# A change to a kernel

A Trainium2 kernel in Tile. Each change is traced through the code before it is run; then its result is given, and at the end why.

## The inputs

The reference program's inputs, by name, type and shape:

~~~text
x: float32 [64, 32, 256]
ctx_1024: float32 [64, 257, 256]
mask_Bx1xSxS2_bf0: bool [64, 1, 32, 257]
L0_xattn_q_w: float32 [256, 256]
L0_xattn_q_b: float32 [256]
L0_xattn_k_w: float32 [256, 256]
L0_xattn_k_b: float32 [256]
L0_xattn_v_w: float32 [256, 256]
L0_xattn_v_b: float32 [256]
L0_xattn_o_w: float32 [256, 256]
L0_xattn_o_b: float32 [256]
L0_attn_Wq: float32 [256, 256]
L0_attn_bq: float32 [256]
L0_attn_Wk: float32 [256, 256]
L0_attn_bk: float32 [256]
L0_attn_Wv: float32 [256, 256]
L0_attn_bv: float32 [256]
L0_attn_Wo: float32 [256, 256]
L0_attn_bo: float32 [256]
L0_ffn_weight: float8_e4m3fn [256, 256]
L0_ffn_weight_scale: float32 []
L0_ffn_bias: float32 [256]
L1_xattn_w_q: float32 [256, 256]
L1_xattn_b_q: float32 [256]
L1_xattn_w_k: float32 [256, 256]
L1_xattn_b_k: float32 [256]
L1_xattn_w_v: float32 [256, 256]
L1_xattn_b_v: float32 [256]
L1_xattn_w_o: float32 [256, 256]
L1_xattn_b_o: float32 [256]
L1_attn_gate_w1: float32 [256, 64]
L1_attn_gate_b1: float32 [64]
L1_attn_gate_w2: float32 [64, 32]
L1_attn_gate_b2: float32 [32]
L1_attn_U_w: float32 [256, 32]
L1_attn_V_w: float32 [256, 32]
L1_attn_conv_w: float32 [256, 3]
L1_attn_out_w: float32 [32, 256]
L1_attn_out_b: float32 [256]
L1_ffn_router_w: float32 [256, 8]
L1_ffn_router_b: float32 [8]
L1_ffn_sw1: float32 [256, 512]
L1_ffn_sb1: float32 [512]
L1_ffn_sw2: float32 [512, 256]
L1_ffn_sb2: float32 [256]
L1_ffn_rw1: float32 [8, 256, 512]
L1_ffn_rb1: float32 [8, 512]
L1_ffn_rw2: float32 [8, 512, 256]
L1_ffn_rb2: float32 [8, 256]
~~~

## The kernel

This version passes the check below. Parts that the changes do not touch are left out, as marked.

~~~python
from contextlib import ExitStack
import concourse.bass as bass
import concourse.tile as tile
from concourse import mybir
from concourse._compat import with_exitstack
F32 = mybir.dt.float32
BF16 = mybir.dt.bfloat16
I32 = mybir.dt.int32
U8, I8 = mybir.dt.uint8, mybir.dt.int8
AF = mybir.ActivationFunctionType
ALU = mybir.AluOpType
AX = mybir.AxisListType
PSUM = bass.MemoryType.PSUM
P = 128
D = 256
NB, S, SK = 64, 32, 257
H, DH = 16, 16
NG, NT = 4, 4
GT = NT * P
NE, HID = 8, 512
# ... lines 21 to 30 left out
V_GB1, V_GB2, V_CONV, V_WS = 18, 19, 20, 26
N_VEC = 27
R_XO0, R_AO0, R_FF, R_XO1, R_GO, R_SB2, R_RB = 0, 256, 512, 768, 1024, 1280, 1536
N_ROW = 1544
N_GW1, N_U, N_V, N_RW = 0, 64, 96, 128
N_NARROW = 136
MF = (2 * NB * S) // (2 * P)
MT = MF + NE - 1
MH = 2 * MF + NE - 1
MS = 20
W1_ROW = 2 * HID + 4
T_BEFORE, T_J = 0, 256
T_Q = T_J + MH
T_ROW = T_Q + P
T_TILE = T_ROW + 1
T_SPARE = T_TILE + 32
T_COL = T_SPARE + MH
N_ROUTE = T_COL + MT
@with_exitstack
def perceiver_kernel(ctx: ExitStack, tc: tile.TileContext, a: dict, out: bass.AP):
    nc = tc.nc
    const = ctx.enter_context(tc.tile_pool(name="const", bufs=1))
    wpool = ctx.enter_context(tc.tile_pool(name="weights", bufs=2))
    small = ctx.enter_context(tc.tile_pool(name="small", bufs=3))
    ypool = ctx.enter_context(tc.tile_pool(name="y", bufs=2))
    xs = [const.tile([P, NT, D], F32, tag=f"x{g}", name=f"x{g}") for g in range(NG)]
    x_view = a["x"].rearrange("(g t p) d -> g p t d", g=NG, p=P)
    cst = const.tile([P, N_CONST], F32, tag="cst", name="cst")
    vec = const.tile([P, N_VEC], F32, tag="vec", name="vec")
    w_cur = wpool.tile([P, 4, 2, D], F32, tag="w", name="w_w_l0x")
    rows = const.tile([P, N_ROW], F32, tag="rows", name="rows")
    ident = cst[:, C_ID : C_ID + P]
    keep = cst[:, C_KEEP : C_KEEP + P]
    m2 = cst[:, C_M2 : C_M2 + 2]
    fold = cst[:, C_R : C_R + 32]
    def row(at, n=D):
        return rows[:, at : at + n]
    ident_bf = const.tile([P, P], BF16, tag="identbf", name="ident_bf")
    in_order = [False]
    all_in_order = [False]
    def kept(ins):
        return tc.keep_in_program_order(ins) if in_order[0] else ins
    class InOrder:
        def __init__(self, engine):
            self.engine = engine
        def __getattr__(self, name):
            def issue(*args, **kw):
                ins = getattr(self.engine, name)(*args, **kw)
                return tc.keep_in_program_order(ins) if all_in_order[0] else ins
            return issue
    vector, scalar, gpsimd, sync = (
        InOrder(e) for e in (nc.vector, nc.scalar, nc.gpsimd, nc.sync)
    )
    shared_bank = [None]
    def mm(ps, **args):
# ... lines 86 to 92 stand in the diff
        mv = small.tile([P, n, 2], F32, tag="mv", name="mv")
        for t in range(n):
            vector.bn_stats(st[:, t, :], x[:, t0 + t, :])
        if apart:
            yield
        for t in range(n):
            vector.bn_aggr(mv[:, t, :], st[:, t, :])
        ve = small.tile([P, n], F32, tag="ve", name="ve")
        vector.tensor_scalar(ve, mv[:, :, 1], EPS, None, ALU.add)
        half = small.tile([P, n], I32, tag="half", name="half")
        vector.tensor_scalar(half, ve.bitcast(I32), 1, None, ALU.logical_shift_right)
# ... lines 104 to 109 stand in the diff
            if eng is vector:
                vector.tensor_tensor(sq, r, r, ALU.mult)
                vector.scalar_tensor_tensor(sq, sq, -0.5, ve, ALU.mult, ALU.mult)
                vector.scalar_tensor_tensor(rn, sq, 1.5, r, ALU.add, ALU.mult)
            else:
                gpsimd.tensor_tensor(sq, r, r, ALU.mult)
                gpsimd.tensor_tensor(sq, sq, ve, ALU.mult)
                gpsimd.tensor_scalar(sq, sq, -0.5, 1.5, ALU.mult, ALU.add)
                gpsimd.tensor_tensor(rn, sq, r, ALU.mult)
            r = rn
        if by_act:
            off = small.tile([P, n], F32, tag="off", name="off")
            gpsimd.tensor_scalar(off, mv[:, :, 0], -1.0, 1.0, ALU.mult, ALU.mult)
            gpsimd.tensor_tensor(off, off, r, ALU.mult)
        yield
        if y is None:
            y = ypool.tile([P, n, D], F32, tag="y", name="y")
        for t in range(n):
            if by_act:
                scalar.activation(
                    y[:, t, :],
                    x[:, t0 + t, :],
                    AF.Identity,
                    bias=off[:, t : t + 1],
                    scale=r[:, t : t + 1],
                )
            else:
                vector.tensor_scalar(
                    y[:, t, :],
                    x[:, t0 + t, :],
                    mv[:, t, 0:1],
                    r[:, t : t + 1],
                    ALU.subtract,
                    ALU.mult,
                )
            if t == 1 and n > 2:
                yield
        return y
    def finish(pieces):
        while True:
            try:
                next(pieces)
            except StopIteration as end:
                return end.value
    def ring(pool, *tags):
        count = [0]
        def get(shape, name, dt=F32):
            tag = tags[count[0] % len(tags)]
            count[0] += 1
            return pool.tile(shape, dt, tag=tag, name=name, bufs=1)
        return get
    def either(*tags):
        count = [0]
        def get(shape, name, dt=F32):
            tag = tags[count[0] % len(tags)]
            count[0] += 1
            pool = later_psum[0] if tag in ("b3", "b4") else psum
            return pool.tile(shape, dt, tag=tag, name=name, bufs=1)
        return get
    def transposed(y, bank, yT):
        for pair in range(y.shape[1] // 2):
            ps = bank([P, 2, 2 * P], "psT")
            for c in range(2):
                for i in range(2):
                    turn(
                        ps[:, c, i * P : (i + 1) * P],
                        y[:, 2 * pair + i, c * P : (c + 1) * P],
                        ident,
                    )
            scalar.copy(yT[:, :, pair * 2 * P : (pair + 1) * 2 * P], ps)
        return yT
    def proj(ps, w, rhs):
        for k in range(2):
            mm(ps, lhsT=w(k), rhs=rhs(k), start=(k == 0), stop=(k == 1))
    attention = ExitStack()
    sb = attention.enter_context(tc.tile_pool(name="at", bufs=1))
    psum = attention.enter_context(tc.tile_pool(name="at_p", bufs=1, space=PSUM))
    pair_pool = ExitStack()
    pair_psum = pair_pool.enter_context(tc.tile_pool(name="at_pair", bufs=1, space=PSUM))
    later_psum = []
    vb_places = ("vb0", "vb1", "vb2", "vb3")
    wide = ("f0", "f1", "f2", "f3", "f4", "f5")
    def small_attentions(layers, first_loads, decode, sides, load_layer1, layer1):
        cos, sin = (cst[:, at : at + S] for at in (C_COS, C_SIN))
        cosq, sinq = (cst[:, at : at + S] for at in (C_COSQ, C_SINQ))
        m4r = cst[:, C_M4R : C_M4R + 4]
        NBT = GT // S
        v_rows = nc.dram_tensor("v_rows", (2, NG, GT, D), F32, kind="Internal").ap()
        pa = ring(psum, "b0", "b1", "b2")
        po = ring(psum, "b6", "b7")
        yTs, kvTs = ring(sb, *wide[0:2]), ring(sb, *wide[2:4])
        near_, part_, far_ = (
            ring(sb, "n0", "n1"), ring(sb, "p0", "p1"), ring(sb, "r0", "r1", "r2"),
        )
        sc_, e_, eT_ = ring(sb, "sc0", "sc1"), ring(sb, "e0", "e1", "e2"), ring(sb, "eT0", "eT1")
        qT_, o_, cT_ = ring(sb, "q0", "q1"), ring(sb, "o0", "o1"), ring(sb, "c0", "c1")
        vbs = []
        for i in range(2):
            vbs.append([])
            for half in range(2):
                vb = sb.tile([P, NBT // 2, 4, 4, DH], F32, tag=vb_places[2 * i + half], name="vb")
                vbs[i].append(vb)
        masks = []
        def mask(which):
            at = C_CAUSAL[which]
# ... lines 215 to 228 stand in the diff
            gpsimd.tensor_tensor(xs[g][:, t], xs[g][:, t], row(layer["o_row"]), ALU.add)
        def group(n, kvT):
            layer, g = order[n]
            return dict(layer, n=n, g=g, kvT=kvT)
        def opened(it):
            yT = transposed(it["y"], pa, yTs([P, 2, GT], "yT"))
            it["yT"] = yT
            if not it["from_ctx"]:
                it["kvT"] = yT
        def rotated(it, i, c):
            src, cs, sn = (
                (it["kvT"], cos, sin) if i == 1 else (it["yT"], cosq, sinq)
            )
            place = "kT" if i == 1 else "qT"
            if c == 0:
                it[place] = kT_all if i == 1 else qT_([P, 2, GT], "qT")
            dst = it[place]
            w, v0 = it["w"], it["v0"]
            ps = pa([P, GT], "ps_qk")
            proj(ps, lambda k: w[:, i, k, c * P : (c + 1) * P], lambda k: src[:, k, :])
            def by_place(table):
                return table.rearrange("p (o q) -> p o q", o=1).to_broadcast([P, 16, S])
# ... lines 251 to 257 stand in the diff
            far = far_([P, GT], "far")
# ... lines 259 to 265 stand in the diff
            else:
                vector.scalar_tensor_tensor(
                    by_seq(near), by_seq(ps), bias, by_place(cs), ALU.add, ALU.mult
                )
            return lambda: gpsimd.tensor_tensor(dst[:, c, :], near, far, ALU.add)
        def spread_keys(it, half, c, part):
            if (c, part) == (0, 0):
                it["kb"][half] = sb.tile(
                    [P, 2, NBT // 2, 4, S], F32, tag=f"kb{half}", name="kb"
                )
            kb, kT = it["kb"][half], it["kT"]
            src = kT[:, c, half * D : (half + 1) * D].rearrange("p (b k) -> p b k", k=S)
            for h in range(2 * part, 2 * part + 2):
                mine = m4r[:, h : h + 1]
                if h != 1:
                    scalar.activation(kb[:, c, :, h, :], src, AF.Copy, scale=mine)
                else:
                    gpsimd.tensor_scalar(
                        kb[:, c, :, h, :], src, mine, 1.0, ALU.mult, ALU.mult
                    )
        def values(it, pair):
            if pair == 0:
                it["v"] = sb.tile([P, NT, D], F32, tag=wide[5], name="v")
            v, kvT, w = it["v"], it["kvT"], it["w"]
            ps_v = pa([P, 2, D], "ps_v")
            for i in range(2):
                t = 2 * pair + i
                proj(
                    ps_v[:, i, :],
                    lambda k: kvT[:, k, t * P : (t + 1) * P],
                    lambda k: w[:, 2, k, :],
                )
            scalar.copy(v[:, 2 * pair : 2 * pair + 2, :], ps_v)
            rows_g = v_rows[it["i"], it["g"]]
            sync.dma_start(
                out=rows_g[pair * D : (pair + 1) * D].rearrange("(t p) d -> p t d", p=P),
                in_=v[:, 2 * pair : 2 * pair + 2, :],
            )
        def blocks(it, half):
            vb = vbs[it["n"] % 2]
            it["vb"] = vb
            rows_h = v_rows[it["i"], it["g"]][half * D : (half + 1) * D].rearrange(
                "(b k) d -> k b d", k=S
            )
            for h in range(4):
                sync.dma_start(
                    out=vb[half][S * h : S * (h + 1), :, h].rearrange("k b g e -> k b (g e)"),
                    in_=rows_h[:, :, 64 * h : 64 * (h + 1)],
                )
        def scores(now, t):
            qT, kb = now["qT"], now["kb"][t // 2]
            pair_bank = pair_psum.tile([P, 2, 512], F32, tag="b34", name="pair_bank")
            for half in range(2):
                rows_h = slice(64 * half, 64 * half + 64)
                for b in range(4):
                    mm(
                        pair_bank[b * S : (b + 1) * S, half, 0:D],
                        lhsT=eye[rows_h],
                        rhs=masks[now["i"]][rows_h].rearrange("p h k -> p (h k)"),
# ... lines 325 to 328 left out
            for c in range(2):
                for b in range(4):
                    for half in range(2):
                        rows_h, at = slice(64 * half, 64 * half + 64), t * P + b * S
                        mm(
                            pair_bank[b * S : (b + 1) * S, half, c * P : (c + 1) * P],
# ... lines 335 to 344 left out
            sc = sc_([P, H, S], "sc")
            vector.tensor_tensor(
                sc.rearrange("p (r h) k -> p r h k", r=2),
# ... lines 348 to 352 left out
            scalar.activation(e, sc, AF.Exp)
            return {"now": now, "t": t, "e": e}
# ... lines 355 to 357 left out
            vector.reciprocal(sm, sm)
            tile_s["sm"] = sm
        def turned(tile_s):
            ps_t = psum.tile([P, 4, P], F32, tag="b5", name="ps_t")
            for hg in range(4):
                turn(
                    ps_t[:, hg, :],
                    tile_s["e"][:, 4 * hg : 4 * hg + 4, :].rearrange("p h k -> p (h k)"),
                    ident,
                )
            eT = eT_([P, 4, P], "eT")
            scalar.copy(eT, ps_t)
            tile_s["eT"] = eT
        def context(tile_s):
            t, eT = tile_s["t"], tile_s["eT"]
            vb = tile_s["now"]["vb"][t // 2]
            ps_o = po([P, 4, 4, DH], "ps_o")
            for hg in range(4):
                for b in range(4):
                    mm(
                        ps_o[b * S : (b + 1) * S, hg],
                        lhsT=eT[:, hg, b * S : (b + 1) * S],
                        rhs=vb[:, 4 * (t % 2) + b, :, hg, :],
                        start=True,
                        stop=True,
                        skip_group_check=True,
                    )
            o = o_([P, H, DH], "o")
            vector.tensor_tensor(
                o,
                ps_o.rearrange("p g h e -> p (g h) e"),
                tile_s["sm"][:, :, None].to_broadcast([P, H, DH]),
                ALU.mult,
            )
            tile_s["o"] = o.rearrange("p h e -> p (h e)")
        def by_feature(tile_s):
            v0 = tile_s["now"]["v0"]
            ps_c = po([P, 2, P], "ps_c")
            for c in range(2):
                turn(ps_c[:, c, :], tile_s["o"][:, c * P : (c + 1) * P], ident)
            cT = cT_([P, 2, P], "cT")
            for c in range(2):
                scalar.activation(
                    cT[:, c, :], ps_c[:, c, :], AF.Identity, bias=vec[:, v0 + 4 + c : v0 + 5 + c]
                )
            tile_s["cT"] = cT
        def project(tile_s):
            now, cT = tile_s["now"], tile_s["cT"]
            ps_p = po([P, D], "ps_p")
            proj(ps_p, lambda k: cT[:, k, :], lambda k: now["w"][:, 3, k, :])
            x = xs[now["g"]][:, tile_s["t"], :]
            vector.tensor_tensor(x, ps_p, x, ALU.add)
        order = [(layer, g) for layer in layers for g in range(NG)]
        last = len(order) - 1
        in_order[0] = all_in_order[0] = True
# ... lines 413 to 443 stand in the diff
        for add in adds[2:]:
# ... lines 445 to 456 stand in the diff
                after = coming
# ... lines 458 to 473 stand in the diff
                kb_now = None
                if n <= last:
                    if t < 2:
                        kb_now = (now, 1, t)
# ... lines 478 to 484 stand in the diff
                if kb_now:
                    spread_keys(*kb_now, 0)
                if line[4]:
                    project(line[4])
# ... lines 489 to 505 stand in the diff
                if kb_now:
                    spread_keys(*kb_now, 1)
                if after is None:
# ... lines 509 to 523 stand in the diff
                    later_psum.append(
                        attention.enter_context(tc.tile_pool(name="at_late", bufs=1, space=PSUM))
                    )
                if line[2]:
# ... lines 528 to 536 stand in the diff
                line = [None] + line[:-1]
            now = after
        shared_bank[0] = ring(psum, "b0", "b1")
    w_next = wpool.tile([P, 4, 2, D], F32, tag="w", name="w_w_l0a")
    def first_loads():
        def row_load(at, n=D):
            sync.dma_start(
                out=rows[:, at : at + n], in_=a["rows"][at : at + n].partition_broadcast(P)
            )
        sync.dma_start(out=xs[0], in_=x_view[0])
        sync.dma_start(out=w_cur[:, 1], in_=a["w_l0x"][:, 1])
        yield
        sync.dma_start(out=cst, in_=a["consts"])
        sync.dma_start(out=vec, in_=a["vecs"])
        for i in (0, 2):
# ... lines 552 to 564 stand in the diff
            yield
            for k in range(i, i + 2):
                sync.dma_start(out=w_next[:, k], in_=a["w_l0a"][:, k])
        yield
        row_load(R_SB2, D + NE)
    w8 = sb.tile([P, 2, D], BF16, tag="w8", name="w8")
    raw = sb.tile([P, 2 * D], I8, tag="raw", name="raw")
    def decode_fp8():
        scratch = sb.tile([P, 2 * D], F32, tag="yT", name="scratch")
        bits = scratch.bitcast(I32)
        vector.tensor_copy(bits, raw)
        yield
        vector.tensor_scalar(
            bits, bits, 20, 0x87F00000, ALU.logical_shift_left, ALU.bitwise_and
        )
        yield
        scalar.activation(
            w8.rearrange("p c d -> p (c d)"), scratch, AF.Identity, scale=2.0**120
        )
        yield
    pending = []
    def catch_up():
        while pending:
            pending.pop(0)()
    def linear(g, by_act=False):
        x = xs[g]
        y = yield from norm_steps(g)
        for t in range(NT // 2):
            gpsimd.tensor_tensor(x[:, t], x[:, t], row(R_FF), ALU.add)
        yield
        am = small.tile([P, NT], F32, tag="am", name="am")
        vector.tensor_reduce(am, y, AX.X, ALU.max, apply_absolute_value=True)
        xsc = small.tile([P, NT], F32, tag="xsc", name="xsc")
        rsc = small.tile([P, NT], F32, tag="rsc", name="rsc")
        osc = small.tile([P, NT], F32, tag="osc", name="osc")
        def scales():
            vector.tensor_scalar(xsc, am, 1e-12, 1.0 / 448.0, ALU.max, ALU.mult)
            vector.reciprocal(rsc, xsc)
            vector.tensor_scalar(osc, xsc, vec[:, V_WS : V_WS + 1], None, ALU.mult)
        pending.append(scales)
        for t in range(NT // 2, NT):
            gpsimd.tensor_tensor(x[:, t], x[:, t], row(R_FF), ALU.add)
        yield
        def scaled(ts):
            for t in ts:
                if by_act:
                    scalar.activation(y[:, t], y[:, t], AF.Copy, scale=rsc[:, t : t + 1])
                else:
                    gpsimd.tensor_scalar(
                        y[:, t], y[:, t], rsc[:, t : t + 1], 1.0, ALU.mult, ALU.mult
                    )
        scaled(range(2 if by_act else NT))
        yield
        qs, qTs = [], []
        def rounded(pair):
# ... lines 620 to 626 left out
            qs.append(q)
# ... lines 628 to 630 left out
            pending.append(sums)
        def by_feature(pair):
# ... lines 633 to 638 left out
            qTs.append(qT)
        def outputs(pair):
# ... lines 641 to 647 left out
            for i in range(2):
                t = 2 * pair + i
                x = xs[g][:, t, :]
# ... lines 651 to 654 left out
        if by_act:
            scaled(range(2, NT))
# ... lines 657 to 668 left out
    def shared_place():
        if not shared_w:
            shared_w.append(wpool.tile([P, 2, 4, D], F32, tag="w", name="w_shared"))
        return shared_w[0]
    def mixer(g, ts, eng=None, by_act=True, early=False):
        n, t0, N = len(ts), ts[0], len(ts) * P
        x = xs[g]
        lent = shared_place() if early else None
        steps = norm_steps(g, eng, True, ts, by_act, lent[:, 1] if early else None)
        next(steps)
        yield
        next(steps)
        yield
        if n > 2:
            next(steps)
            yield
        y = finish(steps)
        for t in ts:
            gpsimd.tensor_tensor(x[:, t], x[:, t], row(R_GO), ALU.add)
# ... lines 688 to 707 left out
        mm(ps, lhsT=gw2, rhs=hub[0:64], start=True, stop=True)
# ... lines 709 to 713 left out
        for c in range(2):
            ps = shared_bank[0]([P, N], "ps_d")
            mm(ps, lhsT=gow[:, c * P : (c + 1) * P], rhs=hub[0:96], start=True, stop=True)
# ... lines 717 to 728 left out
            pending.append(
                lambda dst=dst, src=src, last=tap(2): vector.scalar_tensor_tensor(
                    dst[:, :, 0 : S - 1], src[:, :, 1:S], last, dst[:, :, 0 : S - 1], ALU.mult, ALU.add
# ... lines 732 to 735 left out
            conv.append(got)
# ... lines 737 to 748 left out
    nt_all = NG * NT
# ... lines 750 to 764 left out
    def feature_rows(g):
        i = g // 2
        if ("yT", i) not in yTs:
            yTs["yT", i] = sb.tile([P, 2, 2, GT], F32, tag=vb_places[i], name=f"yT{i}")
        return yTs["yT", i][:, g % 2]
    def normed(g, ts, eng=None, by_act=True):
        n, t0 = len(ts), ts[0]
        x = xs[g]
        steps = norm_steps(g, eng, True, ts, by_act)
        next(steps)
        yield
        next(steps)
        yield
        if n > 2:
            next(steps)
            yield
        y = finish(steps)
# ... lines 782 to 784 left out
        for t in ts:
# ... lines 786 to 796 left out
        at = g * NT + t0
# ... lines 798 to 803 left out
    def choose(t0, n):
        def part(name, tag, shape, dt=F32):
            return routed(name, tag, [P, nt_all, *shape], dt)[:, t0 : t0 + n]
        lg, pe = part("lg", "fq1", [NE]), part("pe", "fqT0", [NE])
# ... lines 808 to 818 left out
        left = part("left", "f4", [NE])
        best = [part(f"best{i}", ("f5", "o1")[i], [NE]) for i in range(2)]
# ... lines 821 to 837 left out
        vector.tensor_tensor(part("chosen", "c0", [NE], BF16), *best, ALU.add)
    hid_bank, out_bank = either("b3", "b4"), ring(psum, "b2", "b6")
    hidden_rows = {}
    def shared_hidden(g, c):
        if g not in hidden_rows:
            if g < 2:
                hidden_rows[g] = sb.tile([P, 4, GT], F32, tag=vb_places[2 + g], name="hT")
            else:
                both = sb.tile([P, 2, 4, GT], F32, tag="kb1", name="hT")
                hidden_rows[2], hidden_rows[3] = both[:, 0], both[:, 1]
        ps = hid_bank([P, GT], "ps_sh")
# ... lines 849 to 851 left out
    def shared_outputs(g, t):
# ... lines 853 to 855 left out
        for c in range(4):
            mm(
# ... lines 858 to 863 left out
        if t % 2 == 1:
            x = xs[g][:, t - 1 : t + 1, :]
            owed.append(lambda: vector.tensor_tensor(x, ps, x, ALU.add))
    out_rows = [None]
    owed = []
    def settle(n=None):
        for _ in range(len(owed) if n is None else n):
            owed.pop(0)()
    hidden_units = iter([(g, c) for g in range(NG) for c in range(4)])
    output_units = iter([(g, t) for g in range(NG) for t in range(NT)])
    def fill_hidden(n):
        for _ in range(n):
            shared_hidden(*next(hidden_units))
    def fill_outputs(n):
        for _ in range(n):
            shared_outputs(*next(output_units))
    plan = {}
    def planned():
        def at(piece, *turns):
            for k in turns:
                plan.setdefault(k, []).append(lambda: next(piece, None))
# ... lines 885 to 889 left out
        for g in range(2):
            k = 16 * g
            at(
                mixer(g, range(NT), early=True),
                *range(k + 24, k + 29), k + 30, k + 31, k + 33, k + 34, k + 36, k + 37,
            )
        norms = [normed(g, range(NT)) for g in range(3)]
        at(mixer(2, range(NT)), 52.5, 53, 54, 54, 55, 56, 57, 58, 59, 60, 61)
# ... lines 898 to 900 left out
        plan.setdefault(66, []).append(lambda: fill_hidden(1))
        at(norms[2], 62, 63, 64, 65)
        plan[65].append(lambda: fill_hidden(1))
        plan[66].append(lambda: fill_hidden(2))
        last_pieces.extend(norms[1:])
        last_pieces.append(normed(3, range(2)))
# ... lines 907 to 910 left out
    def cross_attention(loaded):
        nt = NG * NT
# ... lines 913 to 920 left out
        v_, own_ = ring(sb, "e0", "e1", "e2"), ring(sb, "o0", "o1")
# ... lines 922 to 926 left out
        count = [0]
        def exponentials():
            i = count[0] % 6
            count[0] += 1
# ... lines 931 to 959 left out
        def queries(yT, c, qT):
            ps = pkv([P, GT], "ps_q")
# ... lines 962 to 965 left out
        def by_feature(y):
            return transposed(y, pkv, sb.tile([P, 2, GT], F32, tag="yT", name="yT"))
# ... lines 968 to 1012 left out
        def scores(tile_s, b):
            mask, qb, kT = tile_s["mask"], tile_s["qb"], tile_s["kT"]
            banks = [psc([P, SK], "ps_s") for _ in range(4)]
            for c in range(2):
                for r in range(4):
                    rows_r, at = slice(32 * r, 32 * r + 32), 64 * ((r % 2) ^ c)
                    mm(
# ... lines 1020 to 1047 left out
            tile_s["e"].append(e)
            def weights():
                vector.reciprocal(sm, sm)
                gpsimd.tensor_tensor(
                    tile_s["last"][:, b, :], e[:, :, S1], sm, ALU.mult
# ... lines 1053 to 1058 left out
        def spread(tile_s):
            tile_s["spread"] = []
            for j in range(2):
                x = lx_[j]([P, 8, S], "lx")
                gpsimd.tensor_tensor(
                    x,
                    tile_s["last"].rearrange("p b (c j) -> p (b c) j", j=2)[:, :, j : j + 1].to_broadcast([P, 8, S]),
# ... lines 1066 to 1068 left out
                tile_s["spread"].append(x)
        def last_keys(tile_s):
            ps = pkv([P, 4, 2, S], "ps_le")
            for j in range(2):
                mm(
# ... lines 1074 to 1104 left out
        def turned(tile_s, b, half, eT, by_act=False):
            e = tile_s["e"][b]
            ps_t = psum.tile([P, 2, 2, P], F32, tag="b5", name="ps_t")
            for i in range(2):
                for kc in range(2):
                    turn(
                        ps_t[:, i, kc, :],
                        e[:, 2 * half + i, kc * P : (kc + 1) * P],
                        ident,
                    )
            eT.append(eT_[half]([P, 2, 2, P], "eT"))
            if by_act:
                scalar.copy(eT[half], ps_t)
            else:
                vector.tensor_copy(eT[half], ps_t)
        def context(tile_s, b, eT, v):
            if b == 0:
                tile_s["own"] = own_([P, 2, 4, S], "own")
            if b % 2 == 0:
                tile_s["ps_o"] = psum.tile([P, 2, 2, 2, S], F32, tag="b7", name="ps_o")
            ps_o = tile_s["ps_o"]
            for c in range(2):
                for kc in range(2):
                    for pair in range(4):
                        at, of = 32 * pair, 64 * (pair % 2)
                        mm(
# ... lines 1131 to 1149 left out
        def project(tile_s):
# ... lines 1151 to 1153 left out
            x = xs[tile_s["g"]][:, tile_s["t"], :]
# ... lines 1155 to 1163 left out
        fetched.append(fetch_context(1))
        now = fetched.pop(0)
        last_column(now)
        mask_rows(now)
        for piece in range(4):
            keys(now, piece)
# ... lines 1170 to 1172 left out
        qT = qT_([P, 2, GT], "qT")
# ... lines 1174 to 1178 left out
        def side_work(g):
            yield from linear(g)
            yield
            y = yield from norm_steps(g)
            def bias(t):
                gpsimd.tensor_tensor(xs[g][:, t], xs[g][:, t], row(R_XO1), ALU.add)
# ... lines 1185 to 1191 left out
            qT_next[0] = qT_([P, 2, GT], "qT")
# ... lines 1193 to 1197 left out
        done, before = None, None
        weights, own_heads = None, None
        for i in range(nt + 2):
            g, t = divmod(i, NT)
            after = None
            if i < nt:
                if t == 0:
                    side = side_work(g + 1) if g + 1 < NG else iter(())
                now.update(g=g, t=t, e=[], qb=qb_next)
                now["last"] = last_([P, 4, 4], "last")
                if i + 2 < nt:
                    fetched.append(fetch_context(i + 2))
                elif i + 2 == nt:
                    load_shared()
                if i + 1 < nt:
                    after = fetched.pop(0)
            else:
                now = None
# ... lines 1216 to 1220 left out
            for b in range(4 if i <= nt else 0):
# ... lines 1222 to 1232 left out
                run(NT * i + b - 0.5)
# ... lines 1234 to 1238 left out
                if i > 0:
                    next(side, None)
                run(NT * i + b)
                if after is not None:
                    if b == 0:
                        last_column(after)
                    if b == 2:
                        mask_rows(after)
                    if t < NT - 1 and b >= 2:
                        qb_next.append(head_blocks(qT_next[0], t + 1, b - 2))
                    if t == NT - 1 and b == 3:
                        qb_next = [head_blocks(qT_next[0], 0, c) for c in range(2)]
                    keys(after, b)
                if now is not None:
                    weights = scores(now, b)
                if i == 0:
                    next(side)
# ... lines 1256 to 1261 left out
            done, before, now = before, now, after
# ... lines 1263 to 1267 left out
    def load_layer1():
        w_layer1.append(wpool.tile([P, 4, 2, D], F32, tag="w", name="w_w_l1x"))
# ... lines 1270 to 1279 left out
    def first_sides():
        steps = linear(0, True)
        yield next(steps)
        yield
        yield next(steps)
        yield next(steps)
        yield next(steps)
        catch_up()
        yield next(steps)
        yield
        yield next(steps)
        yield catch_up()
        yield
        yield next(steps)
        yield next(steps)
        catch_up()
        yield next(steps)
        yield
        finish(steps)
        steps = norm_steps(0, apart=True)
        yield next(steps)
        yield next(steps)
        yield
        first_y.append(finish(steps))
        for t in range(NT):
            gpsimd.tensor_tensor(xs[0][:, t], xs[0][:, t], row(R_XO1), ALU.add)
    first_y = []
    layer1 = cross_attention(w_layer1)
    small_attentions(
        [
            {"i": 0, "w": w_cur, "v0": V_L0[0], "from_ctx": True, "o_row": R_XO0},
            {"i": 1, "w": w_next, "v0": V_L0[1], "from_ctx": False, "o_row": R_AO0},
# ... lines 1312 to 1319 left out
    finish(layer1)
    def mixture():
# ... lines 1322 to 1324 left out
        pm = ring(psum, "b5", "b7")
        ph, po = either("b3", "b4", "b0"), ring(psum, "b2", "b6", "b1")
        places = {}
        def carved(tag, shape, name, dt=F32, size=256):
# ... lines 1329 to 1335 left out
            part = whole[:, at : at + n]
            if dt is not F32:
                part = part.bitcast(dt)
            if len(shape) == 2:
                part = part.rearrange("p (a b) -> p a b", b=shape[1])
            return part
# ... lines 1342 to 1383 left out
        finish(late)
# ... lines 1385 to 1387 left out
        mm(ps_k, lhsT=before_bf[:, 0, :], rhs=chosen, start=True, stop=False)
        for s in range(1, nt):
            mm(
# ... lines 1391 to 1400 left out
        mm(ps_n, lhsT=before_bf[:, 1, :], rhs=many, start=True, stop=True)
# ... lines 1402 to 1437 left out
        behind = carved("mu0", [MT, NE], "behind", size=SK)[0:1]
        columns = rc[0:1, T_COL : T_COL + MT][:, :, None].to_broadcast([1, MT, NE])
        gpsimd.tensor_tensor(
            behind, columns, ends[:, 0:1, :].to_broadcast([1, MT, NE]), ALU.subtract
        )
        gpsimd.tensor_scalar(behind, behind, 0.0, 1.0, ALU.is_ge, ALU.mult)
# ... lines 1444 to 1450 left out
        gpsimd.tensor_tensor(behind, behind, of_odd, ALU.subtract)
        whose = carved("mu1", [MT], "whose", size=SK)[0:1]
        gpsimd.tensor_tensor(behind[:, :, 0:4], behind[:, :, 0:4], behind[:, :, 4:8], ALU.add)
        gpsimd.tensor_tensor(behind[:, :, 0:2], behind[:, :, 0:2], behind[:, :, 2:4], ALU.add)
        gpsimd.tensor_tensor(whose, behind[:, :, 0], behind[:, :, 1], ALU.add)
        whose_i = carved("mu1", [MT], "whose_i", I32)[0:1]
        gpsimd.tensor_scalar(whose_i, whose, float(NE - 1), 1.0, ALU.min, ALU.add)
        apart = carved("w8", [NE], "apart")
        vector.scalar_tensor_tensor(apart, past, -2.0, alone, ALU.mult, ALU.add)
# ... lines 1460 to 1465 left out
        vector.tensor_tensor(place, place, by_expert(apart), ALU.mult)
# ... lines 1467 to 1477 left out
        part = carved("lv0", [2, n2], "part")
        vector.tensor_copy(part, part_i)
# ... lines 1480 to 1482 left out
        hTr_, og_ = ring(sb, "q0", "q1"), ring(sb, "e0", "e1", "e2", "eT1")
# ... lines 1484 to 1499 left out
        def first_weights(j):
            its[j]["e"] = e = nc.values_load(
# ... lines 1502 to 1505 left out
                skip_runtime_bounds_check_because="least of 7 and a count, plus 1",
# ... lines 1507 to 1522 left out
        vector.tensor_tensor(
            in_tile,
            part[:, 0, :, None].to_broadcast([P, n2, MH]),
# ... lines 1526 to 1528 left out
        adds = wide_a[:, n2 * MH :].rearrange("p (k a m) -> p k a m", a=2, m=MH)
        scalar.activation(adds[:, :, 1], in_tile, AF.Copy, scale=rc[:, T_ROW : T_ROW + 1])
        vector.tensor_tensor(
            adds[:, :, 0],
# ... lines 1533 to 1539 left out
        for i in range(0, n2, per):
            at = ats([P, per, P], "at", BF16)
            vector.tensor_tensor(
                at,
                part[:, 1, i : i + per, None].to_broadcast([P, per, P]),
# ... lines 1545 to 1549 left out
            for k in range(per):
                mm(
                    ps_i.rearrange("p a m -> p (a m)"),
                    lhsT=at[:, k, :],
                    rhs=adds[:, i + k].rearrange("p a m -> p (a m)"),
# ... lines 1555 to 1571 left out
        spare = carved("lv1", [MH], "spare")
        vector.scalar_tensor_tensor(
            spare,
# ... lines 1575 to 1581 left out
        vector.scalar_tensor_tensor(write_i, row1, -1.0, spare, ALU.add, ALU.add)
# ... lines 1583 to 1610 left out
        def outputs(it):
            n, hT, w2, b2 = it["n"], it["hT"], it["w2"], it["b2"]
            ps = po([P, n, D], "ps_o")
            for i in range(n):
                for c in range(4):
                    mm(
# ... lines 1617 to 1624 left out
            for i in range(n):
# ... lines 1626 to 1632 left out
                for earlier in written:
                    tc.declare_no_dep(wrote.ins, earlier, reason="no two places have one row")
                tc.keep_in_program_order(wrote)
                written.append(wrote.ins)
# ... lines 1637 to 1640 left out
        count = nc.values_load(
# ... lines 1642 to 1646 left out
        with tc.If(count > MS):
# ... lines 1648 to 1674 left out
        whole = sb.tile([P, 4, NT, D], F32, tag="kb0", name="r")
        r = [(whole[:, 0], whole[:, 1]), (whole[:, 2], whole[:, 3])]
        r_ = ring(sb, *wide[0:4])
        r += [tuple(r_([P, NT, D], "r") for _ in range(2)) for _ in range(2)]
# ... lines 1679 to 1681 left out
        def weight(g, which, t):
            at = which * nt + g * NT + t
            return pw[:, at : at + 1]
        def by_scalar(g, which):
            if g == NG - 1 and which == 1:
                return ()
            return range(NT) if which or g == NG - 1 else range(2, NT)
# ... lines 1689 to 1693 left out
        def sum_up(g):
            for which in range(2):
                for t0 in range(0, NT, 2):
                    if t0 in by_scalar(g, which):
                        x = xs[g][:, t0 : t0 + 2, :]
                        vector.tensor_tensor(x, x, r[g][which][:, t0 : t0 + 2, :], ALU.add)
                    else:
                        for t in range(t0, t0 + 2):
                            x = xs[g][:, t, :]
# ... lines 1703 to 1705 left out
                    if which == 1:
                        sync.dma_start(
                            out=out_view[g][:, t0 : t0 + 2], in_=xs[g][:, t0 : t0 + 2]
# ... lines 1709 to 1757 left out
def _layouts(i):
# ... lines 1759 to 1763 left out
    def low(v, at=0):
# ... lines 1765 to 1772 left out
    head, half, pair = j % P // 64 * 8 + j // P * 4 + j % 32 // 8, j % 64 // 32, j % 8
    by_half, by_pair = head * DH + half * 8 + pair, head * DH + 2 * pair + half
# ... lines 1775 to 1779 left out
    got = {
        "consts": _constants(),
        "x": i["x"].reshape(NB * S, D),
        "ctx32T": square(i["ctx_1024"][:, :S].reshape(NB * S, D).T)
        .reshape(P, 2, NG, GT)
# ... lines 1785 to 1788 left out
        "w_l0x": np.stack([square(m) for m in (q[:, by_half], k[:, by_half], v[:, by_head], o)], 1),
# ... lines 1790 to 1817 left out
    for layer, names, order in (
        ("L0_xattn", ("q_b", "k_b", "v_b"), by_half),
        ("L0_attn", ("bq", "bk", "bv"), by_pair),
    ):
        bq, bk, bv = (i[f"{layer}_{n}"] for n in names)
        vecs += [cols(b) for b in (bq[order], bk[order], bv)]
# ... lines 1824 to 1838 left out
def kernel(**inputs):
# ... lines 1840 to 1845 left out
    for name, m in layouts.items():
        arrays[f"in_{name}"] = m
        args[name] = nc.dram_tensor(f"in_{name}", m.shape, mybir.dt.from_np(m.dtype), kind="ExternalInput").ap()
# ... lines 1849 to 1853 left out
~~~

## The check

Each version is built for the chip and then run in the instruction-level simulator with its race detector on. The run must end, and the outputs must be finite and agree with the reference within bounds. A version can fail by a data race, a semaphore race, a deadlock, NaN or inf, wrong values, a read of memory that it has not written, or a refusal by the build. The simulator fills memory that was never written with NaN and refuses most reads of bytes that still belong to an earlier tile. Tile gives a tile its slot at its first write; tiles of one tag take their slots in the order in which the code first writes them, while other ready work may be reordered; a deadlock over slots is found when the kernel is built.

## Change 1, to the kernel above

~~~diff
--- before.py
+++ after.py
@@ -86,7 +86,7 @@
         return kept(nc.tensor.matmul(ps, **args))
     def turn(ps, src, eye):
         return kept(nc.tensor.transpose(ps, src, eye))
-    def norm_steps(g, eng=None, apart=False, ts=range(NT), by_act=False, y=None):
+    def norm_steps(g, eng=None, apart=False, ts=range(NT), by_act=False, y=None, split=False):
         x = xs[g]
         n, t0 = len(ts), ts[0]
         st = small.tile([P, n, 6], F32, tag="st", name="st")
@@ -104,6 +104,8 @@
         r0 = small.tile([P, n], I32, tag="r0", name="r0")
         vector.tensor_scalar(r0, half, -1.0, float(0x5F3759DF), ALU.mult, ALU.add)
         r = r0.bitcast(F32)
+        if split:
+            yield
         for _ in range(3):
             sq = small.tile([P, n], F32, tag="sq", name="sq", bufs=6)
             rn = small.tile([P, n], F32, tag="rn", name="rn", bufs=6)
@@ -215,14 +217,14 @@
             mk = sb.tile([P, 8, S], BF16, tag=f"lx{which}", name=f"mk{which}")
             scalar.copy(mk, cst[:, at : at + S][:, None, :].to_broadcast([P, 8, S]))
             masks.append(mk)
-        def clear(vb, engine):
-            engine.memset(vb.rearrange("p b h g e -> p (b h g e)"), 0.0)
-        def fetch(n):
+        def clear(vb):
+            gpsimd.memset(vb.rearrange("p b h g e -> p (b h g e)"), 0.0)
+        def fetch(n, queue=sync):
             layer, g = order[n]
             if not layer["from_ctx"]:
                 return None
             kvT = kvTs([P, 2, GT], "kvT")
-            sync.dma_start(out=kvT, in_=a["ctx32T"][g])
+            queue.dma_start(out=kvT, in_=a["ctx32T"][g])
             return kvT
         def add_bias(n, t):
             layer, g = order[n]
@@ -251,7 +253,8 @@
             def by_seq(tile_):
                 return tile_.rearrange("p (b q) -> p b q", q=S)
             bias = vec[:, v0 + 2 * i + c : v0 + 2 * i + c + 1]
-            part = part_([P, GT], "part")
+            spare = (it["n"], i) == (0, 1)
+            part = sb.tile([P, GT], F32, tag=f"sc{c}", name="part") if spare else part_([P, GT], "part")
             vector.scalar_tensor_tensor(
                 by_seq(part), by_seq(ps), bias, by_place(sn), ALU.add, ALU.mult
             )
@@ -259,7 +262,7 @@
             for at in range(0, P, S):
                 queue = scalar if (it["n"], i, c) == (0, 0, 1) and at >= 2 * S else sync
                 queue.dma_start(out=far[at : at + S, :], in_=part[at ^ S : (at ^ S) + S, :])
-            near = near_([P, GT], "near")
+            near = sb.tile([P, GT], F32, tag=f"e{c}", name="near") if spare else near_([P, GT], "near")
             if it["n"] > 0:
                 scalar.activation(near, ps, AF.Identity, bias=bias)
                 gpsimd.tensor_tensor(by_seq(near), by_seq(near), by_place(cs), ALU.mult)
@@ -413,31 +416,35 @@
         shared_bank[0] = pa
         kT_all = sb.tile([P, 2, GT], F32, tag=wide[4], name="kT")
         eye = sb.tile([P, S], BF16, tag="eye", name="eye")
+        blank = sb.tile([P, GT], BF16, tag="e2", name="blank")
+        vector.memset(blank, 0.0)
+        idle = psum.tile([P, GT], F32, tag="b5", name="idle")
+        for _ in range(14):
+            mm(idle, lhsT=blank[:, 0:P], rhs=blank, start=True, stop=True)
         loads = first_loads()
         next(loads)
         it = group(0, fetch(0))
         next(loads)
         after = group(1, fetch(1))
-        next(loads)
-        for half in range(2):
-            clear(vbs[0][half], vector)
-            clear(vbs[1][half], gpsimd)
+        for vb in vbs[0] + vbs[1]:
+            clear(vb)
         scalar.copy(ident_bf, ident)
         mask(0)
         it["y"] = finish(norm_steps(order[0][1], vector))
         it["kb"] = [None, None]
-        adds = [rotated(it, 1, 0)]
+        adds = [rotated(it, 1, c) for c in range(2)]
         opened(it)
         mask(1)
         vector.tensor_tensor(eye, ident[:, 0:S], ident[:, 64 : 64 + S], ALU.add)
-        steps = norm_steps(order[1][1], vector, apart=True)
+        steps = norm_steps(order[1][1], vector, apart=True, split=True)
         next(steps)
-        adds.append(rotated(it, 1, 1))
+        next(steps)
         adds[0]()
         for part in range(2):
             spread_keys(it, 0, 0, part)
         adds.append(rotated(it, 0, 0))
         adds.append(rotated(it, 0, 1))
+        next(steps)
         adds[1]()
         for part in range(2):
             spread_keys(it, 0, 1, part)
@@ -445,12 +452,13 @@
             add()
         for pair in range(2):
             values(it, pair)
+        next(loads)
+        coming_kvT = fetch(2, scalar)
+        blocks(it, 0)
         after["y"] = finish(steps)
-        for half in range(2):
-            blocks(it, half)
         now = it
         line = [None] * 5
-        adds = []
+        adds, side = [], None
         layer1_loads = load_layer1()
         for n in range(len(order) + 1):
             if n > 0:
@@ -458,16 +466,27 @@
             if after is not None:
                 after["kb"] = [None, None]
             kvT = coming = None
+            if n == 0:
+                kvT = coming_kvT
+            earlier = side
             if n + 2 <= last:
-                side = norm_steps(order[n + 2][1], None if n else vector, apart=True)
+                side = norm_steps(
+                    order[n + 2][1], None if n else vector, apart=True, split=n == 0
+                )
             else:
                 side = sides
-            def prepare(at):
-                if n + 2 <= last and at:
+            def prepare(count):
+                y = None
+                for _ in range(count if n + 2 <= last else 0):
                     try:
                         next(side)
                     except StopIteration as end:
-                        return end.value
+                        y = end.value
+                return y
+            ahead, behind = {
+                0: ((0, 0, 0, 0), (0, 0, 1, 0)),
+                1: ((0, 0, 1, 2), (0, 1, 0, 0)),
+            }.get(n, ((0, 1, 0, 1), (1, 0, 1, 0)))
             for t in range(NT):
                 if line[2]:
                     turned(line[2])
@@ -478,7 +497,7 @@
                     elif after is not None:
                         kb_now = (after, 0, t - 2)
                 due, adds = adds, []
-                if t == 0:
+                if t == 0 or n == 0:
                     for add in due:
                         add()
                     due = []
@@ -489,17 +508,25 @@
                 if after is None:
                     next(layer1, None)
                 else:
-                    y = prepare(t % 2 == 1)
+                    if n == 1 and t == 0:
+                        next(earlier)
+                    elif n == 1 and t == 1:
+                        after["y"] = finish(earlier)
+                    y = prepare(ahead[t])
                     adds.append(rotated(after, *((1, 0), (1, 1), (0, 0), (0, 1))[t]))
+                    if n < 2 and t == 1:
+                        opened(after)
                 if line[3]:
                     by_feature(line[3])
-                prepare(t % 2 == 0)
+                prepare(behind[t])
+                if (n, t) == (1, 0):
+                    next(earlier)
                 if n + 2 > last:
                     next(side, None)
                     next(side, None)
                 if n > 0:
                     add_bias(n - 1, t)
-                if n > 0 and (t % 2 == 0 or n + 2 > last):
+                if n > 0 and (n, t) != (1, 0) and (t % 2 == 0 or n + 2 > last):
                     next(decode, None)
                 for add in due:
                     add()
@@ -509,15 +536,16 @@
                     next(layer1, None)
                 elif t % 2 == 0:
                     values(after, t // 2)
-                    if (n, t) == (0, 0):
-                        opened(after)
                 elif t == 3:
                     for half in range(2):
                         blocks(after, half)
                     if n + 2 <= last:
                         coming = group(n + 2, kvT)
-                        coming["y"] = y
-                        opened(coming)
+                        if n > 0:
+                            coming["y"] = y
+                            opened(coming)
+                if (n, t) == (0, 1):
+                    blocks(now, 1)
                 line[0] = scores(now, t) if n <= last else None
                 if (n, t) == (last, NT - 1):
                     pair_pool.close()
@@ -528,9 +556,11 @@
                     context(line[2])
                 if line[1]:
                     sums(line[1])
-                if t == 0 and n + 2 <= last:
+                if (n, t) == (1, 0):
+                    next(earlier)
+                if t == 0 and 0 < n <= last - 2:
                     kvT = fetch(n + 2)
-                elif n < 3:
+                elif n < 3 and (n, t) != (0, 0):
                     next(loads, None)
                 elif n >= last - 2:
                     next(layer1_loads, None)
@@ -552,13 +582,16 @@
             sync.dma_start(out=w_cur[:, i], in_=a["w_l0x"][:, i])
         sync.dma_start(out=xs[1], in_=x_view[1])
         yield
-        sync.dma_start(out=xs[2], in_=x_view[2])
-        sync.dma_start(out=w_cur[:, 3], in_=a["w_l0x"][:, 3])
+        scalar.dma_start(out=xs[2], in_=x_view[2])
+        scalar.dma_start(out=w_cur[:, 3], in_=a["w_l0x"][:, 3])
+        yield
         row_load(R_XO0)
+        yield
         sync.dma_start(out=xs[3], in_=x_view[3])
         yield
         sync.dma_start(out=raw, in_=a["w_fp8"])
-        for at in (R_AO0, R_FF, R_XO1, R_GO):
+        row_load(R_AO0)
+        for at in (R_FF, R_XO1, R_GO):
             yield
             row_load(at)
         for i in range(0, 4, 2):
~~~

### Trace

1. Hunks in order.
- `norm_steps` gains `split`, with one more `yield` after `r0`.
- `clear` is always `gpsimd`; `fetch` takes a `queue`.
- `rotated` puts `part` in tag `sc{c}` and `near` in `e{c}` when `(n, i) == (0, 1)`.
- The set-up adds `blank` (tag `e2`, BF16) and `idle` (PSUM tag `b5`, 14 matmuls), issues both key rotations first, and moves `next(loads)`, `fetch(2, scalar)` and `blocks(it, 0)`.
- The loop has `earlier`, the counts `ahead`/`behind`, an early `due` for n=0, a moved `opened(after)`, `blocks(now, 1)` at (0,1), and changed `decode` and `loads` turns.
- `first_loads` sends two loads from `scalar` and has two more yields, one of the row loads losing its own.

2. Steps of the generator. With `apart` and `split`, the stops are: 1 stats, 2 `r0`, 3 Newton, 4 first half of `y`, 5 return. For group 1 the set-up calls `next` twice, then once, then `finish(steps)`, which takes stops 4 and 5. The count fits.

3. Does group 2 get its `y` before `opened`? At n=0, `behind` is (0,0,1,0), so stop 1 falls at t=2. At n=1, `earlier = side` is read before `side` is rebound. At (1,0) three `next(earlier)` lines take stops 2, 3 and 4; none ends the generator, since `t == 1 and n > 2` gives stop 4. At (1,1) `after["y"] = finish(earlier)` returns `y`, and `opened(after)` follows in the same block. `rotated(after, 0, 0)` at t=2 is the first reader of `yT`. At (1,0) and (1,1) only `kvT` is read, which `coming = group(n + 2, kvT)` holds because n=0 sets `kvT = coming_kvT`. Nothing is read early.

4. Group 3 at n=1 has no split: four stops. `behind[1]`=1, `ahead[2]`=1, `ahead[3]`=2 make four, and the last `StopIteration` sets `y` at t=3, where `coming["y"] = y` uses it. For n=2 on, the turns are behind 0, ahead 1, behind 2, ahead 3: four again, returning at t=3. For n+2 > last the count is 0.

5. Loads. Segments: 1 `xs[0]`; 2 constants, `xs[1]`; 3 `xs[2]`, `w_cur[:, 3]`; 4 R_XO0; 5 `xs[3]`; 6 `raw`, R_AO0; 7 R_FF; 8 R_XO1; 9 R_GO; 10 and 11 `w_next`; 12 R_SB2. Three are called in the set-up; `n < 3 and (n, t) != (0, 0)` together with the `t == 0` fetch branch leaves (0,1..3), (1,1..3), (2,1..3): nine, so segment 12 comes at (2,3). Readers: `add_bias(0, 0)` at (1,0) needs R_XO0, loaded (0,1). Group 2's stats at (0,2) need `xs[2]`, issued in the set-up. Group 3's stats at (1,1) need `xs[3]`, issued (0,2). `decode` first reads `raw` at (1,2), issued (0,3). `w_next` is first read by `rotated` for group 4 at n=3, issued (2,1) and (2,2). `w_cur[:, 3]` is read only by `project`. Every write precedes its reader in the code, so the dependency tracking orders them.

6. Decode loses turn (1,0). Its printed body needs three calls: (1,2), (2,0), (2,2). `w8` is wanted by the linear sides, which run from n=6. Three calls occur well before.

7. Does `fetch(2, scalar)` overwrite live keys? `kvTs` has `f2`, `f3`; group 2 takes `f2` from group 0. Group 0's readers are `rotated(it, 1, c)` and `values(it, pair)`, both issued above the fetch. The scalar queue then waits for PE work whose own needs are earlier. `fetch(3)` at (1,0) takes `f3`; group 1's last `values` was at (0,2).

8. Borrowed tags. `sc` is `[P, H, S]` = 512 fp32, as large as `[P, GT]`. `part` in `sc0`/`sc1` is read by the far DMAs; the first `sc_` write is in `scores(now, 0)`, later. `near` in `e0`/`e1` is read by `adds[0]`/`adds[1]`, called before the loop; the `e` tiles come in `scores`. `blank` in `e2` is 1 KiB, read only by the 14 matmuls; the third `e` comes at (0,2). No later tile precedes an accessor of the earlier one, so in-order engines meet no cycle.

9. `far_` has three: r0 and r1 for the keys, r2 for `rotated(it, 0, 0)`, r0 again for `rotated(it, 0, 1)`. Would that wait on an add not yet issued? `adds[0]()` stands above both. The fifth, in the loop, takes r1, and `adds[1]()` has been issued. The query adds run in `for add in adds[2:]`.

10. `idle`: BF16 operands `blank[:, 0:P]` and 512 columns, an fp32 output of 2 KiB, one bank as the Trainium skill's PSUM page requires. `vector.memset(blank, 0.0)` writes all 512 columns first. `b5` is next written by `ps_t` in `turned`, from (0,2). Nothing reads `idle`; its bits do no harm because the PE transposes that follow overwrite rather than add to it.

11. `kT_all` is shared by the groups. With n=0 the add for key c=0 runs at the start of t=1, c=1 at the start of t=2. `spread_keys(now, 1, c)` runs both parts at t=c: c=0 at t=0, c=1 at t=1. So each half is overwritten one turn after its last read, and `(after, 0, 0)` at t=2, `(after, 0, 1)` at t=3 read new data.

12. Value blocks. `blocks(it, 0)` follows both `values` calls; `blocks(now, 1)` runs at (0,1). `context` for tile 2, scored at (0,2), runs at (1,0); tile 0, at (0,2), uses half 0. The four gpsimd memsets come before either DMA, covering whole tiles. `v` in `f5` is rewritten at (0,0) only after its DMAs to `v_rows`, which is a separate row set per group, so the delayed half reads the right rows.

13. `yTs`: group 1 to `f1` at (0,1), group 2 to `f0` at (1,1), group 3 to `f1` at (1,3) after the group 1 query rotations at (0,2), (0,3). `ypool` has two slots: `y2` starts at (1,0) after `y0` was turned; `y3` starts at (1,3) after `opened` of `y1` at (0,1). In `small`, bufs=3 with at most two norms open.

14. Weighing. Each moved read still follows its writer, each shared slot's old accessors come earlier in program order, and the generator counts match. Added operands are legal: a vector memset of SBUF, BF16 matmuls into PSUM, plain DMAs from `scalar` (HWDGE). The riskiest new access is group 2's late `y`, closed by `after["y"] = finish(earlier)` ahead of `opened(after)` at (1,1); next is `near` in `e{c}`, closed by `adds[1]()` before the loop. The forecast is a pass, with residual doubt in the left-out lines around `scores` and `sums`.

Verdict before the run: it passes the check (chance of passing: 88 in 100).

### Result

The version passed the check. It also gave the right result on a Trainium2 chip.

## Why change 1 passed

A near version read memory that it had not written, or went out of bounds:

~~~text
RuntimeError: Attempt to read data for sbuf tensor rows_74 (id: 13) accessed memory that's uninitialized
~~~

From that version to this one:

~~~diff
--- before.py
+++ after.py
@@ -471,7 +471,6 @@
             earlier = side
             if n + 2 <= last:
-                opening = n == 0
                 side = norm_steps(
-                    order[n + 2][1], None if n else vector, apart=True, split=opening
+                    order[n + 2][1], None if n else vector, apart=True, split=n == 0
                 )
             else:
@@ -592,5 +591,4 @@
         yield
         sync.dma_start(out=raw, in_=a["w_fp8"])
-        yield
         row_load(R_AO0)
         for at in (R_FF, R_XO1, R_GO):
~~~

The easiest break is the count of `next(loads...)` against the parts of `first_loads`, because a part that is never reached raises no error. The set-up calls three. The loop calls at turns 1 to 3 of n = 0, 1 and 2, since `elif n < 3 and (n, t) != (0, 0)` drops (0, 0) and the fetch branch takes (1, 0) and (2, 0). That is nine, so twelve in all.

The kernel before the change had eleven parts for those twelve calls. The change adds a `yield` after `w_cur[:, 3]` and one after `row_load(R_XO0)`, which alone makes thirteen. Putting `row_load(R_AO0)` in the part of `raw` removes one, so the twelfth call, at (2, 3), runs `row_load(R_SB2, D + NE)`.

The near version keeps the `yield` between `raw` and `row_load(R_AO0)`. Its thirteenth part is never called, so columns 1280 to 1543 of `rows` are never written. The message names `rows_74` as uninitialized; the reader is likely one of R_SB2 or R_RB, in lines not printed. The change of `opening` is inert.

The deciding rule comes from the code: a generator's tail runs only if it is resumed that far. The chip run gave the right result.

The trace in hindsight. Step 5 decided it: it lists twelve segments, counts three calls and nine, and puts the twelfth at (2,3). The recount agrees. It did not say that no call is left over, and step 14 ranked the late `y` as the riskiest access instead.

Step 10's claim that transposes "overwrite rather than add" rests partly on a guess: the Trainium skill says so for elements of 1 or 2 bytes, while `e` feeds fp32 here and the flag is not printed. The passing runs settle that doubt for this kernel, and the one about left-out lines around `scores` and `sums`.

To carry over. When a change adds or removes a `yield` in a generator of loads that is advanced by a fixed number of `next(loads, None)` calls, count parts against calls and check that the last load is reached before its reader.
